# A change to a kernel

A Trainium2 kernel in Tile for eight cores. Each change is traced through the code before it is run; then its result is given, and at the end why.

## The inputs

From the reference program:

~~~python
kernel_name = 'mk_seq_preln_d2_jaxref_r8_9f8cfd'
~~~

The reference program's inputs, by name, type and shape, before any split over the cores:

~~~text
L0_attn_x: bfloat16 [4, 512, 256]
L0_attn_q_kernel: bfloat16 [16, 256, 128]
L0_attn_kv_kernel: bfloat16 [2, 8, 256, 128]
L0_attn_out_kernel: bfloat16 [16, 128, 256]
L0_attn_q_norm_scale: bfloat16 [128]
L0_attn_k_norm_scale: bfloat16 [128]
L0_ffn_gate_w: bfloat16 [16, 256]
L0_ffn_w1: bfloat16 [16, 352, 256]
L0_ffn_w2: bfloat16 [16, 256, 176]
L0_ffn_shared_w1: bfloat16 [704, 256]
L0_ffn_shared_w2: bfloat16 [256, 352]
L1_attn_Wq: bfloat16 [256, 256]
L1_attn_Wk: bfloat16 [256, 256]
L1_attn_Wv: bfloat16 [256, 256]
L1_attn_Wo: bfloat16 [256, 256]
L1_attn_bo: bfloat16 [256]
L1_ffn_w1: bfloat16 [1024, 256]
L1_ffn_b1: bfloat16 [1024]
L1_ffn_w2: bfloat16 [256, 1024]
L1_ffn_b2: bfloat16 [256]
~~~

## The kernel

This version passes the check below. Parts that the changes do not touch are left out, as marked.

~~~python
import math
import ml_dtypes
import numpy as np
from concourse import bass, mybir
from concourse.libnrt import get_dma_mask_from_physical, logical_to_physical_core_id
BF, F16, F32, I32 = mybir.dt.bfloat16, mybir.dt.float16, mybir.dt.float32, mybir.dt.int32
ACT = mybir.ActivationFunctionType
ALU = mybir.AluOpType
AX = mybir.AxisListType
POOL = mybir.EngineType.Pool
ALL = [list(range(8))]
CORES = ("core_a", "core_b", "hbm")
ATTN_SCALE = 0.08838834764831845
SET_EXP, SET_LN_EXP, SET_GELU, SET_SILU = 0, 6, 10, 18
SUM_LO, SUM_HI = 1e-30, 1e30
def input_shard_spec():
    return {
        "L0_attn_x": (("core_a", "core_b"), None, None),
        "L0_attn_q_kernel": ("hbm", None, None),
        "L0_attn_kv_kernel": (None, "hbm", None, None),
        "L0_attn_out_kernel": ("hbm", None, None),
        "L0_ffn_w1": (CORES, None, None),
        "L0_ffn_w2": (CORES, None, None),
        "L1_ffn_w1": (CORES, None),
        "L1_ffn_w2": (None, CORES),
    }
def _const_tables():
    bf = ml_dtypes.bfloat16
    ident = np.eye(128, dtype=np.float32)
    blk = np.kron(np.eye(2), np.full((64, 64), 1.0 / 128.0)).astype(np.float32)
    p = np.arange(128)[:, None]
    c = np.arange(128)[None, :]
    masks = np.concatenate([(p <= c), (p > c)], axis=1).astype(np.float32)
    negm = np.where(masks > 0, 0.0, -1e30).astype(np.float32)
    frac = np.arange(0, 128, 2, dtype=np.float32) / 128
    ts = np.float32(10000.0) ** frac
    ang = (np.arange(512, dtype=np.float32)[None, :] / ts[:, None]).astype(np.float32)
    cos = np.concatenate([np.cos(ang)] * 2, axis=0)
    sin = np.concatenate([np.sin(ang)] * 2, axis=0)
# ... lines 40 to 42 left out
    for r in range(8):
        f = np.arange(352)
        flat[r].reshape(-1)[:352] = 2 * r + f // 176
    sel = np.zeros((17, 6, 128), np.float32)
    for k, row in enumerate(flat.reshape(24, 128)[:6]):
        sel[row, k, np.arange(128)] = 1.0
    return big, big16, sel.reshape(17, 6 * 128).astype(bf)
def _peer(arm, rank):
    phys = logical_to_physical_core_id(arm.logical - arm.logical % 8 + rank)
    return dict(
        pid=phys % 8,
        routing_id=arm.pa.rid,
        dma_engine_mask=get_dma_mask_from_physical(arm.pa.phys, phys),
    )
def kernel(tc, ins, outs):
    nc = tc.nc
    ins = {k: v[:] for k, v in ins.items()}
    V, S, G, P, SY = nc.vector, nc.scalar, nc.gpsimd, nc.tensor, nc.sync
    pid = nc.sync.partition_id()
    half = pid % 2
    big_np, big16_np, sel_np = _const_tables()
    big_d = nc.inline_tensor(big_np, name="ktab")
    big16_d = nc.inline_tensor(big16_np, name="ktab16")
    sel_d = nc.inline_tensor(sel_np, name="ksel")
    import contextlib
    with contextlib.ExitStack() as st:
        cp = st.enter_context(tc.sbuf_pool(name="consts", bufs=1))
        def T(shape, dt, name):
            return cp.tile(shape, dt, name=name)
        sp = st.enter_context(tc.sbuf_pool(name="small", bufs=4))
        p0cm = tc.sbuf_pool(name="l0", bufs=1)
        l0p = p0cm.__enter__()
        def T0(shape, dt, name):
            return l0p.tile(shape, dt, name=name)
        def act_table(set_id):
            ld = mybir.InstLoadActFuncSet(name=nc.get_next_instruction_name(), act_func_set_id=set_id, ins=[], outs=[])
            return tc.keep_in_program_order(S.add_instruction(ld))
        xin = T0([128, 4, 256], BF, "xin")
        xd = ins["L0_attn_x"].rearrange("b t d -> (b t) d")
        xdt = xd.rearrange("(t p) d -> p t d", p=128)
        kvd = ins["L0_attn_kv_kernel"]
        wk = T0([128, 4, 2, 128], BF, "wk")
        wq = T0([128, 8, 2, 128], BF, "wq")
        wv = T0([128, 4, 2, 128], BF, "wv")
        gq = T0([64, 2, 2], BF, "gq")
        big16 = T([128, 128 + 1024], F16, "big16")
        ident16, cosT, sinT = big16[:, 0:128], big16[:, 128:640], big16[:, 640:1152]
        big = T([128, 1024], BF, "big")
        ident, blk, masks = big[:, 0:128], big[:, 128:256], big[:, 256:512]
        negm2 = big[:, 512:1024].rearrange("p (a b) -> p a b", a=2)
        S.dma_start(out=big16[:, 0:128], in_=big16_d[:, 0:128])
        act_table(SET_LN_EXP)
        for i, nm in ((1, "L0_attn_k_norm_scale"), (0, "L0_attn_q_norm_scale")):
            S.dma_start(out=gq[:, i, :], in_=ins[nm].rearrange("(s p) -> p s", s=2))
        SY.dma_start(out=xin[:, 0:2], in_=xdt[:, 0:2])
        SY.dma_start(out=xin[:, 2:4], in_=xdt[:, 2:4])
        SY.dma_start(out=wk[:], in_=kvd[0].rearrange("n (p k) h -> p n k h", k=2))
        SY.dma_start(out=wq[:], in_=ins["L0_attn_q_kernel"].rearrange("n (p k) h -> p n k h", k=2))
        SY.dma_start(out=big16[:, 128:1152], in_=big16_d[:, 128:1152])
        SY.dma_start(out=wv[:], in_=kvd[1].rearrange("n (p k) h -> p n k h", k=2))
        SY.dma_start(out=big[:, 0:512], in_=big_d[:, 0:512])
        nat1 = T0([128, 2, 3, 256], BF, "nat1")
        for j, p0, p1, e, i0 in ((0, 0, 128, 0, 0), (1, 0, 48, 0, 128), (1, 48, 128, 1, 0), (2, 0, 96, 1, 80)):
            SY.dma_start(
                out=nat1[p0:p1, :, j, :],
                in_=ins["L0_ffn_w1"][e].rearrange("(g i) h -> i g h", g=2)[i0 : i0 + p1 - p0],
            )
        sw1 = ins["L0_ffn_shared_w1"].rearrange("(g i) h -> i g h", g=2)
        SY.dma_start(out=nat1[96:128, :, 2, :], in_=sw1[bass.ds(pid * 32, 32)])
        nat2 = T0([128, 2, 384], BF, "nat2")
        for e in range(2):
            SY.dma_start(
                out=nat2[:, :, e * 176 : (e + 1) * 176],
                in_=ins["L0_ffn_w2"][e].rearrange("(k p) i -> p k i", p=128),
            )
        sw2 = ins["L0_ffn_shared_w2"].rearrange("(k p) i -> p k i", p=128)
        SY.dma_start(out=nat2[:, :, 352:384], in_=sw2[:, :, bass.ds(pid * 32, 32)])
        f1n = T0([128, 256], BF, "f1n")
        SY.dma_start(out=f1n[:], in_=ins["L1_ffn_w1"])
        f2n = T0([128, 2, 128], BF, "f2n")
        SY.dma_start(out=f2n[:], in_=ins["L1_ffn_w2"].rearrange("(k p) f -> p k f", p=128))
        natc = T0([128, 2, 256], BF, "natc")
        SY.dma_start(out=natc[0:96], in_=sw1[256:352])
        natc2 = T0([128, 2, 96], BF, "natc2")
        SY.dma_start(out=natc2[:], in_=sw2[:, :, 256:352])
        gwn = T0([16, 256], BF, "gwn")
        SY.dma_start(out=gwn[:], in_=ins["L0_ffn_gate_w"])
        wo = T0([128, 8, 256], BF, "wo")
        SY.dma_start(out=wo[:], in_=ins["L0_attn_out_kernel"].rearrange("n h d -> h n d"))
        xown = T([128, 2, 256], BF, "xown")
        SY.dma_start(out=xown[:], in_=xd[bass.ds(half * 256, 256)].rearrange("(t p) d -> p t d", p=128))
        l1w = T([128, 3, 2, 256], BF, "l1w")
        for i, nm in enumerate(("L1_attn_Wq", "L1_attn_Wk", "L1_attn_Wv")):
            SY.dma_start(out=l1w[:, i], in_=ins[nm].rearrange("(p k) c -> p k c", k=2))
        SY.dma_start(out=big[:, 512:1024], in_=big_d[:, 512:1024])
        sel = T([17, 6 * 128], BF, "sel")
        b1n = T([128, 8], BF, "b1n")
        b1f = T([128, 8], F32, "b1f")
        ones1 = T([128, 256], BF, "ones1")
        G.memset(ones1[:], 1.0)
        onesf = T([128, 128], F32, "onesf")
        G.memset(onesf[:], 1.0)
        epst = T([128, 4], F32, "epst")
        G.memset(epst[:, 0:1], 1e-5)
        G.memset(epst[:, 1:2], 1e-6)
        G.memset(epst[:, 2:3], math.log(ATTN_SCALE))
        gqf = T0([128, 2, 3], F32, "gqf")
        tabs = T0([128, 2, 4, 512], F16, "tabs")
        wpad = T([128, 2, 2, 16, 32], BF, "wpad")
        G.memset(wpad[:], 0.0)
        SY.dma_start(out=sel[0:17, :], in_=sel_d[:, :])
        SY.dma_start(out=b1n[:], in_=ins["L1_ffn_b1"].rearrange("(r p) -> p r", p=128))
        bob2 = T([128, 2, 256], BF, "bob2")
        SY.dma_start(out=bob2[:, 0, :], in_=ins["L1_attn_bo"].unsqueeze(0).to_broadcast([128, 256]))
        SY.dma_start(out=bob2[:, 1, :], in_=ins["L1_ffn_b2"].unsqueeze(0).to_broadcast([128, 256]))
        va = T([128, 4, 4, 129], F16, "va")
        G.memset(va[:, :, :, 128:129], 1.0)
        every = T([128, 8, 2822], BF, "every")
        slot = T0([128, 2822], BF, "slot")
        wc = T([128, 2, 2, 96], BF, "wc")
        w2c = T([128, 256], BF, "w2c")
        gT = T([128, 2, 16], BF, "gT")
        xnT = T0([128, 2, 512], F16, "xnT")
        qT = T0([128, 4, 2, 512], F16, "qT")
        kT = T0([128, 2, 2, 512], F16, "kT")
        rk = T0([128, 16], F32, "rk")
        send = T([128, 2, 256], F16, "send")
        PT = T0([128, 4, 4, 2, 256], BF, "PT")
        enc = T0([128, 4, 8, 128], F16, "enc")
        rca = T([128, 32], F32, "rca")
        prec = T([128, 2, 256], F16, "prec")
        thr = T([128, 2, 2], F32, "thr")
        x1 = T([128, 2, 256], F32, "x1")
        x2 = T([128, 2, 256], F32, "x2")
        xlT = T([128, 2, 256], F16, "xlT")
        xpT = T([128, 2, 256], F16, "xpT")
        with tc.psum_pool(name="ps0", bufs=1, reuse_waits="tile") as ps0, tc.sbuf_pool(name="w0", bufs=2, reuse_waits="tile") as wp:
            def pt(shape, dt, tag, bufs=1):
                return ps0.tile(shape, dt, name=tag, tag=tag, bufs=bufs)
            xn = T0([128, 4, 256], F16, "xn")
            mv = T0([128, 4, 2], F32, "mv0")
            rs = T0([128, 4], F32, "rs0")
            wkr = T0([128, 2, 2, 2, 2, 64], BF, "wkr")
            wqr = T0([128, 4, 2, 2, 2, 64], BF, "wqr")
            partA = T0([128, 4, 256], F16, "partA")
            fa = T0([128, 2], F32, "fa")
            tl = {}
            def first(key, shape, dt, bufs):
                if key not in tl:
                    tl[key] = wp.tile(shape, dt, name=key[0], bufs=bufs)
                return tl[key]
            def TB(e, i, c):
                col = (0, 1, 0, 2)[c]
                src = sinT if c >= 2 else cosT
                sc_ = gqf[:, i, (0, 1, 0, 2)[c] : (0, 1, 0, 2)[c] + 1]
                if e is S:
                    S.activation(tabs[:, i, c, :], src, ACT.Copy, scale=sc_)
                else:
                    e.tensor_scalar(tabs[:, i, c, :], src, sc_, None, op0=ALU.mult)
            def AR(e, n):
                for s in range(2):
                    if n < 2:
                        V.tensor_copy(wkr[:, n, s], wk[:, 2 * n : 2 * n + 2, :, 64 * s : 64 * s + 64].rearrange("p i k c -> p k i c"))
                    else:
                        n0 = 4 * ((n - 2) // 2) + n % 2
                        V.tensor_copy(wqr[:, n - 2, s], wq[:, n0 : n0 + 3 : 2, :, 64 * s : 64 * s + 64].rearrange("p i k c -> p k i c"))
            def PJ(e, n, s):
                w = wkr[:, n] if n < 2 else wqr[:, n - 2]
                tl["pj", n, s] = pt([128, 512], F32, *(("sc", 2), ("a", 4))[s])
                for k in range(2):
                    P.matmul(tl["pj", n, s][:], lhsT=w[:, s, k].rearrange("p i c -> p (i c)"), rhs=xnT[:, k, :], start=k == 0, stop=k == 1)
            def CP(e, n, s):
                S.copy(first(("qs", n), [128, 2, 512], F16, 4)[:, s, :], tl["pj", n, s][:])
            def SQ(e, n, s):
                qs, sq = tl["qs", n][:, s, :], first(("sq", n), [128, 2, 512], BF, 5)[:, s, :]
                if e is S:
                    S.activation(sq, qs, ACT.Square)
                else:
                    e.tensor_tensor(sq, qs, qs, op=ALU.mult)
            def rot(n):
                return (1, kT[:, n]) if n < 2 else (0, qT[:, n - 2])
            def RU(e, n):
                gi, dst = rot(n)
                V.tensor_tensor(dst, tl["qs", n][:], tabs[:, gi, 0:2, :], op=ALU.mult)
            def RW(e, n):
                gi, dst = rot(n)
                for s in range(2):
                    V.tensor_tensor(first(("w", n), [128, 2, 512], F16, 4)[:, 1 - s, :], tl["qs", n][:, s, :], tabs[:, gi, 2 + s, :], op=ALU.mult)
            def RA(e, n):
                gi, dst = rot(n)
                V.tensor_tensor(dst, dst, tl["w", n][:], op=ALU.add)
            def SSK(e, n):
                tl["ssk", n] = pt([128, 8], F32, "a", 4)
                for j in range(4):
                    for s in range(2):
                        P.matmul(tl["ssk", n][:, 2 * j : 2 * j + 2], lhsT=tl["sq", n][:, s, 128 * j : 128 * j + 128], rhs=blk[:, 0::64], start=s == 0, stop=s == 1)
            def RK(e, n):
                r = rk[:, 8 * n : 8 * n + 8]
                S.activation(r, tl["ssk", n][:], ACT.Ln, bias=epst[:, 1:2])
                S.activation(r, r, ACT.Exp, scale=-0.5, bias=epst[:, 2:3])
            def SS(e, n):
                tl["ss", n] = pt([128, 512], F32, "a", 4)
                for s in range(2):
                    P.matmul(tl["ss", n][:], lhsT=blk, rhs=tl["sq", n][:, s, :], start=s == 0, stop=s == 1)
            def LN(e, n):
                S.activation(tl["ss", n][:], tl["ss", n][:], ACT.Ln, bias=epst[:, 1:2])
            def EX(e, n):
                tl["r", n] = wp.tile([128, 512], F16, name="r", bufs=2)
                S.activation(tl["r", n][:], tl["ss", n][:], ACT.Exp, scale=-0.5)
            def QS(e, n):
                dst = qT[:, n - 2]
                V.tensor_tensor(dst, dst, tl["r", n][:].unsqueeze(1).to_broadcast([128, 2, 512]), op=ALU.mult)
            def VP(e, j):
                tl["v", j] = pt([128, 512], F32, "a", 4)
                for k in range(2):
                    P.matmul(tl["v", j][:], lhsT=xnT[:, k, 128 * j : 128 * j + 128], rhs=wv[:, :, k, :], start=k == 0, stop=k == 1)
            def VC(e, j):
                S.copy(va[:, j, :, 0:128], tl["v", j][:].rearrange("p (g h) -> p g h", g=4))
# ... lines 261 to 269 left out
            def WT(e, b):
                tl["wt", b] = pt([128, 8, 128], BF, "a", 4)
                for i, blck in enumerate(blocks[8 * b : 8 * b + 8]):
                    P.transpose(tl["wt", b][:, i, :], blck, ident)
            def WC(e, b):
                n = len(blocks[8 * b : 8 * b + 8])
                S.copy(slot[:, b * 1024 : b * 1024 + n * 128], tl["wt", b][:, 0:n, :].rearrange("p a b -> p (a b)"))
            def LW(e):
                tl["lw"] = tp = pt([128, 8, 128], BF, "a", 4)
                for g in range(2):
                    for k in range(2):
                        P.transpose(tp[:, g * 2 + k, 0:96], natc[0:96, g, k::2], ident[0:96, 0:96])
                for hh in range(2):
                    P.transpose(tp[0:96, 4 + hh, :], natc2[:, hh, :], ident)
                for k in range(2):
                    P.transpose(tp[:, 6 + k, 0:16], gwn[:, k::2], ident[0:16, 0:16])
            def LC(e):
                tp = tl["lw"]
                V.tensor_copy(wc[:].rearrange("p g k c -> p (g k) c"), tp[:, 0:4, 0:96])
                V.tensor_copy(w2c[0:96, :], tp[0:96, 4:6, :].rearrange("p a b -> p (a b)"))
                V.tensor_copy(gT[:], tp[:, 6:8, 0:16])
            def WS(e, c):
                if c == 0:
                    V.tensor_reduce(fa[:, 0:1], f1n[:], axis=AX.X, op=ALU.add, apply_absolute_value=True)
                    V.tensor_reduce(fa[:, 1:2], f2n[:], axis=AX.XY, op=ALU.add, apply_absolute_value=True)
                    return
                for c in range(3):
                    term = slot[:, 2816 + 2 * c : 2818 + 2 * c]
                    e.tensor_copy(term, fa[:])
                    if c < 2:
                        e.tensor_tensor(fa[:], fa[:], term, op=ALU.subtract)
            def BC(e):
                with tc.collective(replica_groups=ALL, shared_outs=[every[:]], sems=1) as cc:
                    (recv,) = cc.sems
                    inc = cc.remote_dma_broadcast_einops(every[:], slot[:], remote_sem=recv, repeat="R p f -> S p R f")
                    cc.wait_inc(recv, inc, acquire=[every[:]])
            def SC(e, kp, j):
                nq = 256 if j < 3 else 128
                tl["sc", kp, j] = sc = pt([128, 2, 2, 256], F32, "sc", 2)
                for h in range(2):
                    for s in range(2):
                        for i in range(2):
                            b = slice(64 * i, 64 * i + 64)
                            P.matmul(sc[:, i, h, 0:nq], lhsT=kT[b, kp, s, 128 * j : 128 * j + 128], rhs=qT[b, 2 * kp + h, s, 128 * j : 128 * j + nq], start=s == 0, stop=s == 1)
            def XP(e, kp, j, i):
                nq = 256 if j < 3 else 128
                S.activation(PT[:, 2 * kp + i, j, :, 0:nq], tl["sc", kp, j][:, i, :, 0:nq], ACT.Exp, scale=rk[:, kp * 8 + j * 2 + i : kp * 8 + j * 2 + i + 1])
            def MK(e, kp, j, i):
                nq = 256 if j < 3 else 128
                pt_ = PT[:, 2 * kp + i, j, :, 0:nq]
                e.tensor_tensor(pt_, pt_, masks[:, 0:nq].unsqueeze(1).to_broadcast([128, 2, nq]), op=ALU.mult)
            def PV(e, kp, t, i):
                g = 2 * kp + i
                js = [j for j in (t - 1, t) if j >= 0]
                tl["o", t, g] = o = pt([128, 2, 129], F32, "a", 4)
                for h in range(2):
                    for j in js:
                        P.matmul(o[:, h, :], lhsT=PT[:, g, j, h, (t - j) * 128 : (t - j) * 128 + 128], rhs=va[:, j, g, :], start=j == js[0], stop=j == js[-1])
            def RC(e, kp, t, i):
                g = 2 * kp + i
                V.reciprocal(rca[:, t * 8 + 2 * g : t * 8 + 2 * g + 2], tl["o", t, g][:, :, 128])
            def EN(e, kp, t, i):
                g = 2 * kp + i
                rc = rca[:, t * 8 + 2 * g : t * 8 + 2 * g + 2]
                V.tensor_tensor(enc[:, t, 2 * g : 2 * g + 2, :], tl["o", t, g][:, :, 0:128], rc.unsqueeze(2).to_broadcast([128, 2, 128]), op=ALU.mult)
            def ET(e, a, t):
                tl["et", a, t] = pt([128, 4, 128], F16, "a", 4)
                for n in range(4):
                    P.transpose(tl["et", a, t][:, n, :], enc[:, t, 4 * a + n, :], ident16)
            def EC(e, a, t):
                (S.copy if e is S else V.tensor_copy)(enc[:, t, 4 * a : 4 * a + 4], tl["et", a, t][:])
            def OP(e, a, t):
                if a == 0:
                    ops = tl["op", t] = pt([128, 256], F32, "a", 4)
                    ops = ops[:]
                else:
                    if t == 0:
                        tl["ops"] = pt([128, 4, 256], F32, "sc", 2)
                    ops = tl["ops"][:, t, :]
                for n in range(4 * a, 4 * a + 4):
                    P.matmul(ops, lhsT=enc[:, t, n, :], rhs=wo[:, n, :], start=n == 4 * a, stop=n == 4 * a + 3)
            def OC(e, t):
                (S.copy if e is S else V.tensor_copy)(partA[:, t, :], tl["op", t][:])
            def X0(e):
                V.tensor_tensor(x1[:], partA[:, bass.ds(vhalf * 2, 2), :], xown[:], op=ALU.add)
            def FL(e, c):
                if c == 0:
                    ok = sp.tile([128, 32], F32, name="ok")
                    V.tensor_scalar(ok[:], rca[:], SUM_HI, None, op0=ALU.is_le)
                    tl["cnt"] = sp.tile([128, 1], F32, name="cnt")
                    V.scalar_tensor_tensor(ok[:], rca[:], SUM_LO, ok[:], op0=ALU.is_ge, op1=ALU.mult)
                    V.tensor_reduce(tl["cnt"][:], ok[:], axis=AX.X, op=ALU.add)
                elif c == 1:
                    tl["fl"] = pt([1, 1], F32, "a", 4)
                    P.matmul(tl["fl"][:], lhsT=tl["cnt"][:], rhs=onesf[:, 0:1], start=True, stop=True)
                else:
                    tl["flag"] = sp.tile([1, 1], I32, name="fl")
                    V.tensor_scalar(tl["flag"][:], tl["fl"][:], 128.0 * 32 - 0.5, None, op0=ALU.is_lt)
            def SD(e):
                V.tensor_tensor(send[:], partA[:, bass.ds((1 - vhalf) * 2, 2), :], tl["ops"][:, bass.ds((1 - vhalf) * 2, 2), :], op=ALU.add)
# ... lines 370 to 397 left out
            with tc.manual_schedule(engines={mybir.EngineType.PE, mybir.EngineType.Activation, mybir.EngineType.DVE}):
                def stats(t):
                    bs = sp.tile([128, 6], F32, name="bs")
                    V.bn_stats(bs[:], xin[:, t, :])
                    return bs
                def rsqrt(t):
                    S.activation(rs[:, t : t + 2], mv[:, t : t + 2, 1], ACT.Ln, bias=epst[:, 0:1])
                    S.activation(rs[:, t : t + 2], rs[:, t : t + 2], ACT.Exp, scale=-0.5)
                def apply(t):
                    V.tensor_scalar(xn[:, t, :], xin[:, t, :], mv[:, t, 0:1], rs[:, t : t + 1], op0=ALU.subtract, op1=ALU.mult)
                def turn(t0):
                    ps = pt([128, 2, 2, 128], F16, "a", 4)
                    for t in range(2):
                        for k in range(2):
                            P.transpose(ps[:, k, t, :], xn[:, t0 + t, k::2], ident16)
                    return ps
                vhalf = V.partition_id() % 2
                warm = pt([128, 2, 512], F32, "sc", 2)
                def keep_warm(n):
                    for i in range(n):
                        P.matmul(warm[:, 0, 0:256], lhsT=ones1[:, 0:128], rhs=ones1[:], start=True, stop=True)
                keep_warm(22)
                b = [stats(0), stats(1)]
                V.bn_aggr(mv[:, 0, :], b[0][:])
# ... lines 422 to 434 left out
                apply(3)
                V.tensor_scalar(gqf[:, :, 2], gqf[:, :, 1], -1.0, None, op0=ALU.mult)
                keep_warm(4)
                tr2 = turn(2)
                V.tensor_copy(xt[:, :, 0:2, :], tr0[:])
                AR(V, first_pair)
                V.tensor_copy(xt[:, :, 2:4, :], tr2[:])
                keep_warm(5)
                engine = dict(S=S, V=V, G=G, P=P)
                for task in order:
# ... lines 445 to 450 left out
            with tc.If(flag != 0):
# ... lines 452 to 457 left out
                with tc.For_i(0, 2, 1) as kp:
                    kk = xn[:].rearrange("p t d -> p (t d)").rearrange("p (s t) -> p s t", s=2)
                    V.tensor_copy(kk.rearrange("p s t -> p (s t)"), kf[:, bass.ds(kp * 1024, 1024)])
                    with tc.For_i(0, 2, 1) as h:
                        qq = xin[:].bitcast(F16).rearrange("p t d -> p (t d)").rearrange("p (s t) -> p s t", s=2)
                        V.tensor_copy(qq.rearrange("p s t -> p (s t)"), qf[:, bass.ds(kp * 2048 + h * 1024, 1024)])
                        for i in range(2):
                            b = slice(64 * i, 64 * i + 64)
                            for t in range(4):
                                js = [j for j in (t - 1, t) if j >= 0]
                                n_ = len(js)
                                sm = wp.tile([128, 2, 128], F32, name="sm", bufs=1)
                                for c, j in enumerate(js):
                                    m0 = (t - j) * 128
                                    sc = pt([128, 128], F32, "a", 4)
                                    for s in range(2):
                                        P.matmul(sc[:], lhsT=kk[b, s, 128 * j : 128 * j + 128], rhs=qq[b, s, 128 * t : 128 * t + 128], start=s == 0, stop=s == 1)
                                    ssb = wp.tile([128, 128], F32, name="ssb", bufs=1)
                                    V.scalar_tensor_tensor(ssb[:], sc[:], rk[:, bass.ds(kp * 8 + (j * 2 + i), 1)], masks[:, m0 : m0 + 128], op0=ALU.mult, op1=ALU.mult)
                                    V.tensor_tensor(ssb[:], ssb[:], negm2[:, 0, m0 : m0 + 128], op=ALU.add)
                                    st_ = pt([128, 128], F32, "a", 4)
                                    P.transpose(st_[:], ssb[:], identf[:])
                                    V.tensor_copy(sm[:, c, :], st_[:])
                                mx = sp.tile([128, 1], F32, name="mx")
                                V.tensor_reduce(mx[:], sm[:, 0:n_, :], axis=AX.XY, op=ALU.max, negate=True)
                                pb = wp.tile([128, 2, 128], BF, name="pb", bufs=1)
                                S.activation(pb[:, 0:n_, :], sm[:, 0:n_, :], ACT.Exp, bias=mx[:])
                                o = pt([128, 129], F32, "a", 4)
                                for c, j in enumerate(js):
                                    st_ = pt([128, 128], BF, "a", 4)
                                    P.transpose(st_[:], pb[:, c, :], ident)
                                    pj = wp.tile([128, 128], BF, name="pj", bufs=1)
                                    V.tensor_copy(pj[:], st_[:])
                                    P.matmul(o[:], lhsT=pj[:], rhs=vf[:, j, bass.ds(kp * 258 + 129 * i, 129)], start=c == 0, stop=c == n_ - 1)
                                rr = sp.tile([128, 1], F32, name="rr")
                                V.reciprocal(rr[:], o[:, 128:129])
                                V.tensor_scalar(ef[:, t, bass.ds(kp * 512 + h * 128 + 256 * i, 128)], o[:, 0:128], rr[:], None, op0=ALU.mult)
                part = wq[:, 0:4].bitcast(F16).rearrange("p n k h -> p n (k h)")
                encs = wk[:].bitcast(F16).rearrange("p n k h -> p (n k) h")
                eff = enc[:].rearrange("p t n h -> p (t n h)")
                pf = part.rearrange("p t d -> p (t d)")
                with tc.For_i(0, 4, 1) as t:
                    et = pt([128, 8, 128], F16, "a", 4)
                    for n in range(8):
                        P.transpose(et[:, n, :], eff[:, bass.ds(t * 1024 + 128 * n, 128)], ident16)
                    V.tensor_copy(encs, et[:])
                    ops = pt([128, 256], F32, "a", 4)
                    for n in range(8):
                        P.matmul(ops[:], lhsT=encs[:, n, :], rhs=wo[:, n, :], start=n == 0, stop=n == 7)
                    V.tensor_copy(pf[:, bass.ds(t * 256, 256)], ops[:])
                po = part.rearrange("p t d -> p (t d)")
                V.tensor_copy(send[:].rearrange("p t d -> p (t d)"), po[:, bass.ds((1 - vhalf) * 512, 512)])
                V.tensor_tensor(x1[:], part[:, bass.ds(vhalf * 2, 2), :], xown[:], op=ALU.add)
                V.memset(ops4[:], 0.0)
            V.tensor_tensor(x1[:], x1[:], ops4[:, bass.ds(vhalf * 2, 2), :], op=ALU.add)
        for i in range(2):
            G.tensor_copy(wpad[:, i, :, :, 0:16], l1w[:, i].rearrange("p k (n c) -> p k n c", c=16))
        def pair_exchange(dst, src_of, stream):
            with tc.collective(replica_groups=ALL, shared_outs=[dst[:]], sems=1, stream=stream) as cc:
                (recv,) = cc.sems
                for arm in tc.SwitchCoreId(n=128, engines=[POOL]):
                    rank = arm.logical % 8
                    to = _peer(arm, rank ^ 1)
                    cc.remote_dma(dst[:], src_of(rank), remote_sem=recv, **to)
                    cc.wait_inc(recv, bin(to["dma_engine_mask"]).count("1"), acquire=[dst[:]])
        G.tensor_copy(b1f[:], b1n[:])
        pair_exchange(prec, lambda rank: send[:], "x0")
        p0cm.__exit__(None, None, None)
        p2 = st.enter_context(tc.sbuf_pool(name="l1", bufs=1, reuse_waits="tile"))
        def T2(shape, dt, name):
            return p2.tile(shape, dt, name=name)
        fq = T2([128, 2, 8, 256], BF, "fq")
        gath = T2([128, 2, 8, 256], BF, "gath")
        fneg = T2([128, 2, 8, 256], BF, "fneg")
        x3 = T2([128, 2, 256], F32, "x3")
        x2b = T2([128, 2, 256], F32, "x2b")
        x3b = T2([128, 2, 256], F32, "x3b")
        v1a = T2([128, 4, 16, 32], F16, "v1a")
        ones16 = T2([128, 32], F16, "ones16")
        wop = T2([128, 4, 256], BF, "wop")
        with tc.psum_pool(name="ps1", bufs=1, reuse_waits="tile") as ps1, tc.sbuf_pool(name="w1", bufs=3, reuse_waits="tile") as wp:
            def pt(shape, dt, tag, bufs=1):
                return ps1.tile(shape, dt, name=tag, tag=tag, bufs=bufs)
            xm = T([128, 2, 256], F16, "xm")
            xmT = T([128, 2, 256], F16, "xmT")
            comb = T([128, 2, 17], BF, "comb")
            G.memset(comb[:, :, 16:17], 1.0)
            combT = T([17, 256], BF, "combT")
            lgs = T([128, 2, 16], F32, "lgs")
            m8 = T([128, 2, 8], F32, "m8")
            ex = T([128, 2, 16], F32, "ex")
            th = T([128, 2, 16], F32, "th")
            sm = T([128, 2], F32, "esum")
            held = {}
            def block(i):
                return 128 if i < 24 else 96
            def gate_up(i):
                r, j = divmod(i, 3)
                n = block(i)
                gu = pt([128, 2, 256], F32, "gu", 4)
                for g in range(2):
                    for k in range(2):
                        if i < 24:
                            c0 = ((j * 2 + g) * 2 + k) * 128
                            w = every[:, r, c0 : c0 + 128]
                        else:
                            w = wc[:, g, k, :]
                        P.matmul(gu[0:n, g, :], lhsT=w, rhs=xmT[:, k, :], start=k == 0, stop=k == 1)
                sg = wp.tile([128, 256], BF, name="sg")
                S.activation(sg[0:n], gu[0:n, 0, :], ACT.Silu)
                return gu, sg
            def hidden(i, gu, sg):
                n = block(i)
                held[i] = wp.tile([128, 256], BF, name="hh", bufs=9)
                V.tensor_tensor(held[i][0:n], gu[0:n, 1, :], sg[0:n], op=ALU.mult)
            def down(i):
                r, j = divmod(i, 3)
                n = block(i)
                if i == 24:
                    return held[i]
                ac = wp.tile([128, 256], BF, name="ac")
                if r < RB:
                    cb = pt([128, 256], F32, "cb")
                    P.matmul(cb[0:n], lhsT=sel[0:17, 128 * i : 128 * i + n], rhs=combT[:], start=True, stop=True)
                    cb = cb[:]
                else:
                    cb = cbs[r][:, j, r - cb_first[r], :]
                V.tensor_tensor(ac[0:n], cb[0:n], held[i][0:n], op=ALU.mult)
                return ac
            RB = 2
            comb_d = nc.dram_tensor("comb_rows", [17, 256], BF)
            cbs, cb_first = {}, {}
            def spread():
                SY.dma_start(out=comb_d[:, :], in_=combT[0:17, :])
                for r0, r1 in ((2, 4), (4, 8)):
                    m = r1 - r0
                    c = wp.tile([128, 3, m, 256], BF, name=f"cbs{r0}", bufs=1)
                    ev = comb_d[2 * r0 : 2 * r1 : 2, :].unsqueeze(0)
                    od_ = comb_d[2 * r0 + 1 : 2 * r1 : 2, :].unsqueeze(0)
                    one = comb_d[16:17, :].unsqueeze(0)
                    for j, a, b, src in ((0, 0, 128, ev), (1, 0, 48, ev), (1, 48, 128, od_), (2, 0, 96, od_), (2, 96, 128, one)):
                        SY.dma_start(out=c[a:b, j], in_=src.to_broadcast([b - a, m, 256]))
                    for r in range(r0, r1):
                        cbs[r], cb_first[r] = c, r0
            def add_out(i, ac):
                r, j = divmod(i, 3)
                n = block(i)
                w2 = every[:, r, 1536 + 256 * j : 1792 + 256 * j] if i < 24 else w2c[0:96, :]
                for t in range(2):
                    P.matmul(y[t][:], lhsT=ac[0:n, 128 * t : 128 * t + 128], rhs=w2, start=i == seq[0], stop=i == seq[-1])
            with tc.manual_schedule(engines={mybir.EngineType.PE, mybir.EngineType.Activation, mybir.EngineType.DVE}):
                warm = pt([128, 256], F32, "gu", 4)
                def keep_warm(n):
                    for i in range(n):
                        P.matmul(warm[:], lhsT=ones1[:, 0:128], rhs=ones1[:], start=True, stop=True)
                keep_warm(20)
                mv = T([128, 2, 2], F32, "mvm")
                rs = T([128, 2], F32, "rsm")
                fsum = sp.tile([128, 2], F32, name="fsum")
                V.tensor_reduce(fsum[:], every[:, :, 2816:2822].rearrange("p r (c i) -> p i r c", i=2), axis=AX.XY, op=ALU.add)
                fs = pt([128, 2], F32, "misc")
                P.matmul(fs[:], lhsT=onesf[:], rhs=fsum[:], start=True, stop=True)
                V.tensor_scalar(thr[:, :, 0], fs[:], 1.0 / 262144.0, 1e-8, op0=ALU.mult, op1=ALU.max)
                V.tensor_scalar(thr[:, :, 1], thr[:, :, 0], -0.5, None, op0=ALU.mult)
                V.tensor_scalar(thr[:, :, 0], thr[:, :, 0], 0.5, None, op0=ALU.mult)
                keep_warm(4)
                for t in range(2):
                    V.tensor_tensor(x1[:, t, :], x1[:, t, :], prec[:, t, :], op=ALU.add)
                bss = []
                for t in range(2):
                    bss.append(sp.tile([128, 6], F32, name="bs"))
                    V.bn_stats(bss[t][:], x1[:, t, :])
                for t in range(2):
                    V.bn_aggr(mv[:, t, :], bss[t][:])
                    S.activation(rs[:, t : t + 1], mv[:, t, 1:2], ACT.Ln, bias=epst[:, 0:1])
                    S.activation(rs[:, t : t + 1], rs[:, t : t + 1], ACT.Exp, scale=-0.5)
                act_table(SET_SILU)
                for t in range(2):
                    V.tensor_scalar(xm[:, t, :], x1[:, t, :], mv[:, t, 0:1], rs[:, t : t + 1], op0=ALU.subtract, op1=ALU.mult)
                y = []
                for t in range(2):
                    xt = pt([128, 2, 128], F16, f"y{t}")
                    for k in range(2):
                        P.transpose(xt[:, k, :], xm[:, t, k::2], ident16)
                    V.tensor_copy(xmT[:, :, 128 * t : 128 * t + 128], xt[:])
                    keep_warm(2)
                lg = pt([128, 2, 16], F32, "misc")
                for t in range(2):
                    for k in range(2):
                        P.matmul(lg[:, t, :], lhsT=xmT[:, k, 128 * t : 128 * t + 128], rhs=gT[:, k, :], start=k == 0, stop=k == 1)
                V.tensor_copy(lgs[:], lg[:])
                for t in range(2):
                    V.max(m8[:, t, :], lgs[:, t, :])
                V.tensor_tensor(th[:], lgs[:], m8[:, :, 0:1].to_broadcast([128, 2, 16]), op=ALU.subtract)
                seq = [24] + list(range(24))
                first = [gate_up(24)]
                S.activation(th[:], th[:], ACT.Tanh, scale=0.5)
                first += [gate_up(0), gate_up(1), gate_up(2)]
                V.tensor_scalar(ex[:], th[:], -1.0, 1.0, op0=ALU.mult, op1=ALU.add)
                V.reciprocal(ex[:], ex[:])
                hidden(24, *first[0])
                V.scalar_tensor_tensor(ex[:], th[:], 1.0, ex[:], op0=ALU.add, op1=ALU.mult)
                V.tensor_tensor(th[:], lgs[:], m8[:, :, 5:6].to_broadcast([128, 2, 16]), op=ALU.is_ge)
                V.tensor_reduce(sm[:], ex[:], axis=AX.X, op=ALU.add)
                hidden(0, *first[1])
                V.reciprocal(sm[:], sm[:])
                V.tensor_tensor(ex[:], ex[:], th[:], op=ALU.mult)
                hidden(1, *first[2])
                V.tensor_tensor(comb[:, :, 0:16], ex[:], sm[:].unsqueeze(2).to_broadcast([128, 2, 16]), op=ALU.mult)
                hidden(2, *first[3])
                hidden(3, *gate_up(3))
                gu4 = gate_up(4)
                ct = pt([17, 2, 128], BF, "misc")
                for t in range(2):
                    P.transpose(ct[:, t, :], comb[:, t, :], ident)
                S.copy(combT[0:17, :], ct[:].rearrange("p t c -> p (t c)"))
                spread()
                hidden(4, *gu4)
                y = [pt([128, 256], F32, f"y{t}") for t in range(2)]
                for c in range(2):
                    G.tensor_scalar(fneg[:, c], every[:, :, 2304 + 256 * c : 2560 + 256 * c], thr[:, c, 1:2], None, op0=ALU.is_lt)
                G.memset(wop[:], 0.0)
                for a in range(4):
                    SY.dma_start(out=wop[32 * a : 32 * a + 16], in_=ins["L1_attn_Wo"].rearrange("(g a c) d -> a c g d", g=4, a=4)[a])
                G.memset(v1a[:], 0.0)
                G.memset(v1a[:, :, :, 16:17], 1.0)
                G.memset(ones16[:], 1.0)
                done = 0
                queue = []
                for q in range(6, 25):
                    gu = gate_up(seq[q])
                    i = seq[done]
                    queue.append((i, down(i)))
                    done += 1
                    hidden(seq[q], *gu)
                    while len(queue) > 1:
                        add_out(*queue.pop(0))
                    if q in (8, 12):
                        c = (q - 8) // 4
                        V.tensor_scalar(fq[:, c], every[:, :, 2304 + 256 * c : 2560 + 256 * c], thr[:, c, 0:1], None, op0=ALU.is_gt)
                        G.tensor_tensor(fq[:, c], fq[:, c], fneg[:, c], op=ALU.subtract)
                while done < 25:
                    i = seq[done]
                    queue.append((i, down(i)))
                    done += 1
                    add_out(*queue.pop(0))
                while queue:
                    add_out(*queue.pop(0))
                act_table(SET_LN_EXP)
        with tc.psum_pool(name="ps2", bufs=1, reuse_waits="tile") as ps2, tc.sbuf_pool(name="w2", bufs=3, reuse_waits="tile") as wp:
            def pt(shape, dt, tag, bufs=1):
                return ps2.tile(shape, dt, name=tag, tag=tag, bufs=bufs)
            def keep_warm(n, tile):
                for i in range(n):
                    P.matmul(tile, lhsT=ones1[:, 0:128], rhs=ones1[:], start=True, stop=True)
            xl = T2([128, 2, 256], F16, "xl")
            xf = T2([128, 2, 256], F16, "xf")
# ... lines 715 to 724 left out
            def stats(src):
                bs = sp.tile([128, 6], F32, name="bs")
                V.bn_stats(bs[:], src)
                return bs
            def aggregate(c, t, bs):
                V.bn_aggr(mv[:, c, t, :], bs[:])
                r = rs[:, c, t : t + 1]
                S.activation(r, mv[:, c, t, 1:2], ACT.Ln, bias=epst[:, 0:1])
                S.activation(r, r, ACT.Exp, scale=-0.5)
            def norm_apply(c, t, src, dst):
                V.tensor_scalar(dst, src, mv[:, c, t, 0:1], rs[:, c, t : t + 1], op0=ALU.subtract, op1=ALU.mult)
            def norm_turn(t, src, dstT, copy):
                xt = pt([128, 2, 128], F16, "ob", 4)
                for k in range(2):
                    P.transpose(xt[:, k, :], src[:, k::2], ident16)
                copy(dstT, xt[:])
            def pj_bank():
                return pt([128, 2, 256], F32, "ob", 4)
            def project(i, h, src, dst, copy, which=(0, 1)):
                ps = pj_bank()
                for a in which:
                    for k in range(2):
                        P.matmul(ps[:, a, :], lhsT=wpad[:, i, k, 8 * h + 4 * a : 8 * h + 4 * a + 4, :], rhs=src[:, k, :], start=k == 0, stop=k == 1)
                a0, a1 = which[0], which[-1] + 1
                copy(dst[:, 2 * h + a0 : 2 * h + a1, :], ps[:, a0:a1])
            def values(s, src, fill=0):
                ps = pj_bank()
                keep_warm(fill, ps[:, 0, :])
                for t in range(2):
                    for k in range(2):
                        P.matmul(ps[:, t, :], lhsT=src[:, k, 128 * t : 128 * t + 128], rhs=l1w[:, 2, k, :], start=k == 0, stop=k == 1)
                V.tensor_copy(v1a[:, 2 * s : 2 * s + 2, :, 0:16], ps[:].rearrange("p t (n c) -> p t n c", c=16))
            pts = {}
            def probs(hp, c, fill=0):
                hg, i0 = divmod(2 * hp, 4)
                sc = pt([128, 2, 2, 256], F32, "sc", 2)
                keep_warm(fill, sc[:, 0, 0, :])
                for jj in range(2):
                    for a in range(2):
                        b0 = 32 * (i0 + a)
                        jt = 2 * c + jj
                        P.matmul(sc[:, a, jj, :], lhsT=k1T[b0 : b0 + 32, hg, 128 * jt : 128 * jt + 128], rhs=q1T[b0 : b0 + 32, hg, :], start=True, stop=True)
                pe = wp.tile([128, 2, 2, 256], BF, name="pe", bufs=11)
                S.activation(pe[:], sc[:], ACT.Exp, scale=0.25)
                pts[hp, c] = pe
            def open_group():
                return [pt([128, 512], F32, "ob", 4) for _ in range(2)]
            def weighted(og, g, hps, jts, which):
                for w in which:
                    for jt in jts:
                        for hp in hps:
                            for a in range(2):
                                n = 2 * hp + a
                                b = 32 * (n % 4)
                                lhsT = ones16[:] if w else v1a[:, jt, n, :]
                                P.matmul(og[w][b : b + 32, 0:256], lhsT=lhsT, rhs=pts[hp, jt // 2][:, a, jt % 2, :], start=jt == 0, stop=jt == 3)
            def normalise(og, g, eng):
                if eng is V:
                    V.reciprocal(rcT[:, g, :], og[1][:, 0:256])
                else:
                    S.activation(rcT[:, g, :], og[1][:, 0:256], ACT.Ln)
                    S.activation(rcT[:, g, :], rcT[:, g, :], ACT.Exp, scale=-1.0)
                V.tensor_tensor(oT[:, g, :], og[0][:, 0:256], rcT[:, g, :], op=ALU.mult)
            def check_range(g):
                G.tensor_scalar(okT[:, g, 0, :], rcT[:, g, :], SUM_LO, None, op0=ALU.is_ge)
                G.tensor_scalar(okT[:, g, 1, :], rcT[:, g, :], SUM_HI, None, op0=ALU.is_le)
            def count(fps, g):
                for c in range(2):
                    P.matmul(fps[0:1, 0, 0:256], lhsT=ones1[:, 0:1], rhs=okT[:, g, c, :], start=g + c == 0, stop=g + c == 4)
            def out_proj(ps, gs):
                for t in range(2):
                    for g in gs:
                        P.matmul(ps[t][:, 0:256], lhsT=oT[:, g, 128 * t : 128 * t + 128], rhs=wop[:, g, :], start=g == 0, stop=g == 3)
            fls = sp.tile([1, 256], F32, name="fls")
            cnt = sp.tile([1, 1], F32, name="cnt")
            fli = sp.tile([1, 1], I32, name="fl")
            def finish(ps, fps=None):
                bs = []
                for t in range(2):
# ... lines 804 to 814 left out
                if fps:
                    V.tensor_scalar(fli[:], cnt[:], 256.0 * 1024 - 0.5, None, op0=ALU.is_lt)
                for t in range(2):
                    norm_turn(t, xf[:, t, :], xfT[:, :, 128 * t : 128 * t + 128], V.tensor_copy)
            def ffn():
                yp = [pt([128, 512], F32, "sc", 2) for _ in range(2)]
                def down(r):
                    for t in range(2):
                        P.matmul(yp[t][:, 0:256], lhsT=hT[:, r, 128 * t : 128 * t + 128], rhs=fq[:, 1, r, :], start=r == 0, stop=r == 7)
                        if r == 7:
                            V.tensor_tensor(outb[:, t, :], x3b[:, t, :], yp[t][:, 0:256], op=ALU.add)
# ... lines 826 to 835 left out
            with tc.manual_schedule(engines=ENG3):
                warm = pt([128, 256], F32, "sc", 2)[:]
                keep_warm(14, warm)
                bs = []
                for t in range(2):
# ... lines 841 to 847 left out
                for t in range(2):
                    norm_turn(t, xl[:, t, :], xlT[:, :, 128 * t : 128 * t + 128], (V.tensor_copy, S.copy)[t])
                    keep_warm(2, warm)
            pair_exchange(xpT, lambda rank: xlT[:], "x1")
            G.memset(gath[:], 0.0)
            for t in range(2):
                G.tensor_tensor(x2b[:, t, :], x2[:, t, :], bob2[:, 0, :], op=ALU.add)
            with tc.manual_schedule(engines=ENG3):
                project(1, 0, xlT, k1T[:, :, 0:256], S.copy, (0,))
                project(0, 0, xlT, q1T, V.tensor_copy, (0,))
                keep_warm(4, warm)
                probs(0, 0)
                probs(1, 0)
# ... lines 861 to 908 left out
                check_range(3)
                keep_warm(6, fps[:, 1, 0:256])
                out_proj(ps, (3,))
                keep_warm(4, fps[:, 1, 0:256])
                count(fps, 3)
                keep_warm(12, fps[:, 1, 0:256])
                finish(ps, fps)
                flag1 = nc.values_load(fli[:], min_val=0, max_val=1)
            with tc.If(flag1 != 0):
# ... lines 918 to 923 left out
                with tc.For_i(0, 4, 1) as hg:
                    qk = wp.tile([128, 768], F16, name="qk", bufs=1)
                    V.tensor_copy(qk[:, 0:256], qf[:, bass.ds(hg * 256, 256)])
                    V.tensor_copy(qk[:, 256:768], kf[:, bass.ds(hg * 512, 512)])
                    for i in range(4):
                        for t in range(2):
                            s = pt([128, 2, 2, 256], F32, "sc", 2)
                            sf = s[:, 0].rearrange("p a b -> p (a b)")
                            P.matmul(sf, lhsT=qk[32 * i : 32 * i + 32, 128 * t : 128 * t + 128], rhs=qk[32 * i : 32 * i + 32, 256:768], start=True, stop=True)
                            mx = sp.tile([128, 1], F32, name="mx")
                            V.tensor_reduce(mx[:], sf, axis=AX.X, op=ALU.max)
                            V.tensor_scalar(mx[:], mx[:], -0.25, None, op0=ALU.mult)
                            pb = wp.tile([128, 512], BF, name="pb1", bufs=1)
                            S.activation(pb[:], sf, ACT.Exp, scale=0.25, bias=mx[:])
# ... lines 938 to 940 left out
                            pj = wp.tile([128, 4, 128], BF, name="pj1", bufs=1)
# ... lines 942 to 945 left out
                            rr = sp.tile([128, 1], F32, name="rr")
                            V.reciprocal(rr[:], o[:, 16:17])
                            V.tensor_scalar(o1[:, t, bass.ds(hg * 128 + 32 * i, 16)], o[:, 0:16], rr[:], None, op0=ALU.mult)
                for t in range(2):
                    tp = pt([128, 4, 128], F16, "ob", 4)
# ... lines 951 to 977 left out
~~~

## The check

Each version is built for the chip and then run in the instruction-level simulator with its race detector on. The run must end, and the outputs must be finite and agree with the reference within bounds. A version can fail by a data race, a semaphore race, a deadlock, NaN or inf, wrong values, a read of memory that it has not written, or a refusal by the build. The simulator fills memory that was never written with NaN and refuses most reads of bytes that still belong to an earlier tile. Tile gives a tile its slot at its first write; tiles of one tag take their slots in the order in which the code first writes them, while other ready work may be reordered; a deadlock over slots is found when the kernel is built.

## Change 1, to the kernel above

~~~diff
--- before.py
+++ after.py
@@ -135,7 +135,7 @@
         for i, nm in enumerate(("L1_attn_Wq", "L1_attn_Wk", "L1_attn_Wv")):
             SY.dma_start(out=l1w[:, i], in_=ins[nm].rearrange("(p k) c -> p k c", k=2))
         SY.dma_start(out=big[:, 512:1024], in_=big_d[:, 512:1024])
-        sel = T([17, 6 * 128], BF, "sel")
+        sel = T([128, 6 * 128], BF, "sel")
         b1n = T([128, 8], BF, "b1n")
         b1f = T([128, 8], F32, "b1f")
         ones1 = T([128, 256], BF, "ones1")
@@ -150,6 +150,7 @@
         tabs = T0([128, 2, 4, 512], F16, "tabs")
         wpad = T([128, 2, 2, 16, 32], BF, "wpad")
         G.memset(wpad[:], 0.0)
+        G.memset(sel[:], 0.0)
         SY.dma_start(out=sel[0:17, :], in_=sel_d[:, :])
         SY.dma_start(out=b1n[:], in_=ins["L1_ffn_b1"].rearrange("(r p) -> p r", p=128))
         bob2 = T([128, 2, 256], BF, "bob2")
@@ -542,7 +543,8 @@
             xmT = T([128, 2, 256], F16, "xmT")
             comb = T([128, 2, 17], BF, "comb")
             G.memset(comb[:, :, 16:17], 1.0)
-            combT = T([17, 256], BF, "combT")
+            combT = T([128, 256], BF, "combT")
+            G.memset(combT[:], 0.0)
             lgs = T([128, 2, 16], F32, "lgs")
             m8 = T([128, 2, 8], F32, "m8")
             ex = T([128, 2, 16], F32, "ex")
@@ -578,7 +580,7 @@
                 ac = wp.tile([128, 256], BF, name="ac")
                 if r < RB:
                     cb = pt([128, 256], F32, "cb")
-                    P.matmul(cb[0:n], lhsT=sel[0:17, 128 * i : 128 * i + n], rhs=combT[:], start=True, stop=True)
+                    P.matmul(cb[0:n], lhsT=sel[:, 128 * i : 128 * i + n], rhs=combT[:], start=True, stop=True)
                     cb = cb[:]
                 else:
                     cb = cbs[r][:, j, r - cb_first[r], :]
@@ -606,31 +608,31 @@
                 for t in range(2):
                     P.matmul(y[t][:], lhsT=ac[0:n, 128 * t : 128 * t + 128], rhs=w2, start=i == seq[0], stop=i == seq[-1])
             with tc.manual_schedule(engines={mybir.EngineType.PE, mybir.EngineType.Activation, mybir.EngineType.DVE}):
-                warm = pt([128, 256], F32, "gu", 4)
+                warm = pt([128, 256], F32, "y1")
                 def keep_warm(n):
                     for i in range(n):
                         P.matmul(warm[:], lhsT=ones1[:, 0:128], rhs=ones1[:], start=True, stop=True)
-                keep_warm(20)
+                keep_warm(16)
                 mv = T([128, 2, 2], F32, "mvm")
                 rs = T([128, 2], F32, "rsm")
                 fsum = sp.tile([128, 2], F32, name="fsum")
                 V.tensor_reduce(fsum[:], every[:, :, 2816:2822].rearrange("p r (c i) -> p i r c", i=2), axis=AX.XY, op=ALU.add)
                 fs = pt([128, 2], F32, "misc")
                 P.matmul(fs[:], lhsT=onesf[:], rhs=fsum[:], start=True, stop=True)
+                keep_warm(14)
+                for t in range(2):
+                    V.tensor_tensor(x1[:, t, :], x1[:, t, :], prec[:, t, :], op=ALU.add)
+                bss = []
+                for t in range(2):
+                    bss.append(sp.tile([128, 6], F32, name="bs"))
+                    V.bn_stats(bss[t][:], x1[:, t, :])
+                for t in range(2):
+                    V.bn_aggr(mv[:, t, :], bss[t][:])
+                    S.activation(rs[:, t : t + 1], mv[:, t, 1:2], ACT.Ln, bias=epst[:, 0:1])
+                    S.activation(rs[:, t : t + 1], rs[:, t : t + 1], ACT.Exp, scale=-0.5)
                 V.tensor_scalar(thr[:, :, 0], fs[:], 1.0 / 262144.0, 1e-8, op0=ALU.mult, op1=ALU.max)
                 V.tensor_scalar(thr[:, :, 1], thr[:, :, 0], -0.5, None, op0=ALU.mult)
                 V.tensor_scalar(thr[:, :, 0], thr[:, :, 0], 0.5, None, op0=ALU.mult)
-                keep_warm(4)
-                for t in range(2):
-                    V.tensor_tensor(x1[:, t, :], x1[:, t, :], prec[:, t, :], op=ALU.add)
-                bss = []
-                for t in range(2):
-                    bss.append(sp.tile([128, 6], F32, name="bs"))
-                    V.bn_stats(bss[t][:], x1[:, t, :])
-                for t in range(2):
-                    V.bn_aggr(mv[:, t, :], bss[t][:])
-                    S.activation(rs[:, t : t + 1], mv[:, t, 1:2], ACT.Ln, bias=epst[:, 0:1])
-                    S.activation(rs[:, t : t + 1], rs[:, t : t + 1], ACT.Exp, scale=-0.5)
                 act_table(SET_SILU)
                 for t in range(2):
                     V.tensor_scalar(xm[:, t, :], x1[:, t, :], mv[:, t, 0:1], rs[:, t : t + 1], op0=ALU.subtract, op1=ALU.mult)
~~~

### Trace

1. Hunks in the diff's order.
 - `sel` grows from 17 to 128 partitions, still 6*128 bf16 per partition.
 - `G.memset(sel[:], 0.0)` is added before the DMA into `sel[0:17, :]`.
 - `combT` grows from [17, 256] to [128, 256], with a new `G.memset(combT[:], 0.0)`.
 - `down`: the `cb` matmul's stationary operand becomes `sel[:, 128 * i : 128 * i + n]`, and the moving operand stays `combT[:]`, now 128 rows.
 - `warm` moves from tag `"gu"` with 4 slots to tag `"y1"`, for which `pt` defaults to bufs=1.
 - `keep_warm(20)` becomes 16, and `keep_warm(4)` becomes 14 and moves ahead of the `thr` ops.
 - The three `thr` ops move below the `x1` add, statistics and rsqrt.

2. Space for `sel` and `combT`. Bytes per partition stay 1536 and 512. A tile with fewer partitions reserves its bytes on all 128, so SBUF does not grow.

3. Bytes of `sel`. The memset writes partitions 0..127, then the DMA writes 0..16. Is the DMA ordered after the memset? They are on different engines and overlap in rows 0..16, a write-after-write on one tile that Tile tracks and gives a semaphore. Rows 17..127 stay 0.0, so no NaN fill remains. The memset is on GpSimd into SBUF, which is legal.

4. Bytes of `combT`. The memset on GpSimd precedes `S.copy(combT[0:17, :], ...)` in the code and overlaps it, so the copy waits. `spread` reads `combT[0:17, :]` after the copy. The `cb` matmul contracts 128 rows: rows 0..16 are as before, and rows 17..127 contribute 0.0 * 0.0. Only r = 0 and 1 take this path (`RB = 2`), so i = 0..5 and columns reach 128*5+128 = 768, the width of `sel`. Operands start at partition 0 on both sides, and the output is [128, 256] fp32, 1024 bytes, inside one bank. Closed.

5. Moved `thr` ops. `fs` takes the single `misc` slot and is read by the first `thr` op. The next `misc` tile is `lg`, first written by PE after the transposes of `xmT`. Does `lg` wait on something behind it? On DVE the `thr` ops still come before the `xm` ops, `xmT` copies and `lgs` copy. So `fs` is released from instructions ahead of everything that depends on `lg`; no cycle. `thr` is read by `fneg` and `fq` much later, written before both. `rs`, `mv` and `bss` use the same writers in the same relative order, and `act_table(SET_SILU)` still follows both Ln/Exp pairs. Closed.

6. PSUM total in `ps1`. Printed tags are `gu` (4 slots), `cb`, `misc`, `y0` and `y1`, which makes 4+1+1+1+1 = 8 banks of 2 KiB, the whole of PSUM. Moving `warm` adds no tag: [128, 256] fp32 is 1024 bytes, and a `y1` tile is padded to one bank anyway. Space closes.

7. The life of `warm`. Its accesses are the matmuls of every `keep_warm` call in this block, since the function closes over `warm`: `keep_warm(16)`, `keep_warm(14)`, and then, unchanged by the diff, the call at the end of this loop:
 `xt = pt([128, 2, 128], F16, f"y{t}")`, then `P.transpose(xt[:, k, :], ...)`, then `V.tensor_copy(xmT[...], xt[:])`, then `keep_warm(2)`.
 The `keep_warm(2)` stands at the indentation of the copy, so it runs once per t.

8. Run the loop.
 - t = 0: `xt` has tag `y0`, one free slot. Two transposes, a DVE copy, then two matmuls into `warm`, which holds the only `y1` slot. Nothing conflicts.
 - t = 1: `xt` has tag `y1`, bufs=1. Its first write is `P.transpose(xt[:, 0, :], xm[:, 1, 0::2], ident16)`, and at that write it needs the slot that `warm` holds. After the transposes and the copy, `keep_warm(2)` writes `warm` two more times.

9. Can `warm` give up the slot before the t = 1 transposes? A tile's release depends on all its accessors, and the last two accessors of `warm` are the two matmuls after the t = 1 transposes. Could those matmuls be issued earlier? They read only `ones1`, so data does not hold them, but the block is inside `tc.manual_schedule(engines={mybir.EngineType.PE, ...})`, which lists PE; its issue order there is the written one. The Trainium skill also states that matmuls on TensorE start and complete in program order. The cycle is therefore:
 - the t = 1 transpose waits for the release of `warm`;
 - that release waits for the last `keep_warm(2)`;
 - that `keep_warm(2)` stands behind the transpose on PE.
 No second slot exists for `y1`.

10. Was this cycle present before the change? `warm` was in `gu` with four slots. `gate_up(24)` is the first later `gu` tile and comes after the last `keep_warm(2)`; the t = 1 `xt` had `y1` to itself. The old placement closes because three other slots and the later order remained; the new one does not.

11. Could both tiles instead share the bytes, giving a race or stale read? That requires the slot to be handed over while `warm` has accessors outstanding, which slot allocation by release rules out. The later `y = [pt([128, 256], F32, f"y{t}") ...]` takes `y1` after `xt`, and would be fine by itself.

12. Weighing. The zero-filled `sel` and `combT` rows and the moved `thr` ops are sound. The `y1` tag for `warm` puts a tile's last use behind the next tile's first write on one in-order engine with one slot. This does not depend on timing and arises while the kernel is built, so it precedes any numeric check. The left-out lines are in other functions and blocks and do not enter this cycle. The forecast is a slot deadlock found at build.

Verdict before the run: it deadlocks (chance of passing: 4 in 100).

### Result

The version deadlocked.

~~~text
concourse.bass_interp.DeadlockException: Deadlock detected!
Tile y1_1532 (needed by I-1533, InstMatmult from kernel.py::643) is waiting for a slot of tag 'y1' (without tag= or offset=, a tile's tag is its name) of pool 'ps1' (bufs=1); all of that tag's slots are held by y1_1471.
If the tiles on a line above must be live at the same time, raise bufs= for their tag or give some of them another tag.
Core 0, ins I-1534, InstMatmult from kernel.py::643 deadlocked waiting for instruction I-1533, InstMatmult from kernel.py::643 to start in instruction I-1534
Core 0, ins I-1535, InstTensorCopy from kernel.py::644 deadlocked waiting for instruction I-1533, InstMatmult from kernel.py::643 to complete in instruction I-1535
Core 0, ins I-1535, InstTensorCopy from kernel.py::644 deadlocked waiting for instruction I-1534, InstMatmult from kernel.py::643 to complete in instruction I-1535
Core 0, ins I-1536, InstMatmult from kernel.py::614 deadlocked waiting for instruction I-1534, InstMatmult from kernel.py::643 to start in instruction I-1536
Core 0, ins I-1537, InstMatmult from kernel.py::614 deadlocked waiting for instruction I-1536, InstMatmult from kernel.py::614 to start in instruction I-1537
Core 0, ins I-1539, InstMatmult from kernel.py::649 deadlocked waiting for instruction I-1537, InstMatmult from kernel.py::614 to start in instruction I-1539
Core 0, ins I-1540, InstMatmult from kernel.py::649 deadlocked waiting for instruction I-1539, InstMatmult from kernel.py::649 to start in instruction I-1540
Core 0, ins I-1541, InstMatmult from kernel.py::649 deadlocked waiting for instruction I-1535, InstTensorCopy from kernel.py::644 to complete in instruction I-1541
Core 0, ins I-1541, InstMatmult from kernel.py::649 deadlocked waiting for instruction I-1540, InstMatmult from kernel.py::649 to start in instruction I-1541
Core 0, ins I-1542, InstMatmult from kernel.py::649 deadlocked waiting for instruction I-1535, InstTensorCopy 
~~~

## Trying a fix

Step 9 found this fault. `y1_1532` is the t = 1 `xt`, first written by I-1533 (line 643); `y1_1471` is `warm`, whose last matmuls, I-1536 and I-1537 (line 614), queue behind it. `warm` needs a tag first reused after them: `cb` supplies that and stays off `gu`.

~~~diff
--- before.py
+++ after.py
@@ -609,5 +609,5 @@
                     P.matmul(y[t][:], lhsT=ac[0:n, 128 * t : 128 * t + 128], rhs=w2, start=i == seq[0], stop=i == seq[-1])
             with tc.manual_schedule(engines={mybir.EngineType.PE, mybir.EngineType.Activation, mybir.EngineType.DVE}):
-                warm = pt([128, 256], F32, "y1")
+                warm = pt([128, 256], F32, "cb")
                 def keep_warm(n):
                     for i in range(n):
~~~

The t = 1 `xt` now finds `y1` empty. The first `cb` tile of `down` is written at q = 7, long after the last `keep_warm(2)`, so `warm` is released by then. The shape equals that of `cb`, and the banks stay 4+1+1+1+1 = 8. A second fault could hide in the zero-filled `sel` and `combT` or in the moved `thr` ops, but all their writes precede their reads, so that risk is small. Chance of passing: 94 in 100.

The patched version passed the check.

The run confirms that the order on `cb` closes and the outputs hold under the check; the patched version was not run on a chip. The patch cures the fault for the check. It gives up only the tag `y1` for `warm`: `warm` stays off `gu`, and `cb` is idle until `down(0)`. The padded rows and the moved `thr` ops passed only together.

## Why change 1 failed

The rule comes from Tile's release, which depends on all accessors of a tile, and from the written order that `tc.manual_schedule` keeps on PE: a one-slot tag cannot serve a tile whose later use is ordered behind the next tile's first write. Before the change, `warm` was in `gu`, whose next tile, in `gate_up(24)`, is first written after the last `keep_warm(2)`.

On a chip. The build stops while the instructions are being ordered, so no program exists and nothing reaches a chip.

The trace in hindsight. The forecast of a slot deadlock at build was right, and steps 8 and 9 decided it.

Step 10 is loose in its reason: "three other slots and the later order remained" names the slots beside the order, but the order alone suffices, as the patched version passes with one-slot `cb`.

The patched version keeps the padded `sel` and `combT` and the moved `thr` ops, so its result bears out the conclusions of steps 3 to 5 under this check.

To carry over. When a scratch tile moves to another tag of a pool, count that tag's slots and find the scratch tile's last use, including calls through a closure such as `keep_warm`; that use must not be ordered behind the first write of the tile that needs the slot, whether by a dependency or by the written order of an engine under a manual schedule.
